# A change to a kernel

A Trainium2 kernel in raw Bass. Each change is traced through the code before it is run; then its result is given, and at the end why.

## The inputs

From the reference program:

~~~python
kernel_name = 'mk_audio_tower_d4_tok_audfeat512_r4_236fba'
~~~

The reference program's inputs, by name, type and shape:

~~~text
x: float32 [8, 375, 23]
L0_tok_W: float32 [128, 115]
L0_tok_b: float32 [128]
L0_tok_gamma: float32 [128]
L0_tok_beta: float32 [128]
L0_attn_conv_w: float32 [128, 1, 4]
L0_attn_conv_b: float32 [128]
L0_attn_Wq: float32 [512, 128]
L0_attn_Mk_W2: float32 [64, 128]
L0_attn_Mk_W1: float32 [512, 64]
L0_attn_Mv_W2: float32 [64, 128]
L0_attn_Mv_W1: float32 [512, 64]
L0_attn_Meta_W2: float32 [64, 128]
L0_attn_Meta_W1: float32 [8, 64]
L0_attn_Malpha_W2: float32 [64, 128]
L0_attn_Malpha_W1: float32 [8, 64]
L0_attn_Mvh_W2: float32 [64, 512]
L0_attn_Mvh_W1: float32 [512, 64]
L0_attn_normk_g: float32 [512]
L0_attn_normk_b: float32 [512]
L0_attn_normq_g: float32 [512]
L0_attn_normq_b: float32 [512]
L0_attn_out_W: float32 [128, 512]
L0_attn_out_b: float32 [128]
L0_ffn_gate_w: float32 [128, 16]
L0_ffn_gate_b: float32 [16]
L0_ffn_shared_w1: float32 [128, 192]
L0_ffn_shared_b1: float32 [192]
L0_ffn_shared_w2: float32 [96, 128]
L0_ffn_shared_b2: float32 [128]
L0_ffn_shared_act: float32 [5]
L0_ffn_expert_w1: float32 [16, 128, 192]
L0_ffn_expert_b1: float32 [16, 192]
L0_ffn_expert_w2: float32 [16, 96, 128]
L0_ffn_expert_b2: float32 [16, 128]
L0_ffn_expert_act: float32 [16, 5]
L1_attn_w_qkv: float32 [384, 128]
L1_attn_w_out: float32 [128, 128]
L1_attn_b_out: float32 [128]
L1_ffn_router_w: float32 [128, 8]
L1_ffn_router_b: float32 [8]
L1_ffn_w1: float32 [8, 128, 512]
L1_ffn_b1: float32 [8, 512]
L1_ffn_w2: float32 [8, 512, 128]
L1_ffn_b2: float32 [8, 128]
L2_attn_q_w: float32 [128, 128]
L2_attn_kv_w: float32 [256, 128]
L2_ffn_Wg: float32 [128, 8]
L2_ffn_W: float32 [8, 128, 512]
L2_ffn_V: float32 [8, 128, 512]
L2_ffn_W2: float32 [8, 512, 128]
L3_attn_q_w: float32 [128, 128]
L3_attn_q_b: float32 [128]
L3_attn_q_g: float32 [128]
L3_attn_q_beta: float32 [128]
L3_attn_q_mu: float32 [128]
L3_attn_q_var: float32 [128]
L3_attn_k_w: float32 [128, 128]
L3_attn_k_b: float32 [128]
L3_attn_k_g: float32 [128]
L3_attn_k_beta: float32 [128]
L3_attn_k_mu: float32 [128]
L3_attn_k_var: float32 [128]
L3_attn_v_w: float32 [128, 128]
L3_attn_v_b: float32 [128]
L3_attn_v_g: float32 [128]
L3_attn_v_beta: float32 [128]
L3_attn_v_mu: float32 [128]
L3_attn_v_var: float32 [128]
L3_attn_p_w: float32 [128, 128]
L3_attn_p_b: float32 [128]
L3_attn_p_g: float32 [128]
L3_attn_p_beta: float32 [128]
L3_attn_p_mu: float32 [128]
L3_attn_p_var: float32 [128]
L3_ffn_gate_w: float32 [8, 128]
L3_ffn_biases: float32 [8]
L3_ffn_w1: float32 [8, 128, 256]
L3_ffn_w3: float32 [8, 128, 256]
L3_ffn_w2: float32 [8, 256, 128]
L3_ffn_sw1: float32 [128, 256]
L3_ffn_sw3: float32 [128, 256]
L3_ffn_sw2: float32 [256, 128]
~~~

## The kernel

This version passes the check below. Parts that the changes do not touch are left out, as marked.

~~~python
from contextlib import ExitStack
import concourse.bass as bass
from concourse import mybir
F32 = mybir.dt.float32
BF16 = mybir.dt.bfloat16
U32 = mybir.dt.uint32
ALU = mybir.AluOpType
ACT = mybir.ActivationFunctionType
AX_X = mybir.AxisListType.X
P = 128
B, L = 8, 371
D = 128
T3 = 3
LP = T3 * P
# ... lines 15 to 25 left out
class Room:
    def __init__(self, memory):
        self.memory, self.taken = memory, 0
    def lay(self, shape):
        n = 1
        for x in shape[1:]:
            n *= x
        v = self.memory[0:shape[0], self.taken:self.taken + n]
        self.taken += n
        assert self.taken <= self.memory.shape[1], self.taken
        letters = "abcdef"[:len(shape) - 1]
        if len(shape) > 2:
            v = v.rearrange("p (" + " ".join(letters) + ") -> p " + " ".join(letters),
                            **{c: x for c, x in zip(letters[1:], shape[2:])})
        return v
class Core:
    def __init__(self, nc, ctx, W, out):
        self.nc, self.ctx, self.W, self.out = nc, ctx, W, out
        self.ps = ctx.enter_context(nc.psum_tensor("psum", [P, 8, 512], F32))
        self.h = self.sb("h", [P, (B + 1) * T3, D])
        self.ident = self.sb("ident", [P, P])
# ... lines 47 to 52 left out
        self.xT = self.sb("xT", [P, 2, LP])
        self.w_l03 = self.sb("w_l03", [P, 9 * 3 * 256])
        self.w_l1 = self.sb("w_l1", [P, 8 * 1024])
        self.w_l2 = self.sb("w_l2", [P, 8 * 1536])
# ... lines 57 to 71 left out
    def phase_sem(self, name):
        sem = self.phase_sems.enter_context(self.nc.semaphore(name))
# ... lines 74 to 86 left out
    def carve(self, shape, anew=False):
        if anew:
            self.scratch.taken = 0
        return self.scratch.lay(shape)
    def tile(self, b, t, rows=P):
        return self.h[0:rows, bass.ds(b * T3 + t, 1), :]
    def load(self, key, dst, src, after=None):
# ... lines 94 to 97 left out
    def weight(self, key, name, shape, broadcast=False, room=None):
        t = self.sb(name, shape)[:] if room is None else room.lay(shape)
# ... lines 100 to 106 left out
    def ln_stats(self, dve, pos, b, half, at=None):
        at = b if at is None else at
        n = b + 9 * pos
        for t in range(T3):
            i = dve.bn_stats(self.ln_st[:, half, t, :], self.tile(at, t).rearrange("p a d -> p (a d)"))
# ... lines 112 to 117 left out
        dve.tensor_scalar(self.ln_ve[:, half, :], self.ln_mv[:, half, :, 1], EPS, None, ALU.add).then_inc(self.ln_var, 1)
# ... lines 119 to 122 left out
    def ln_apply(self, dve, pos, b, half, at=None):
        n, at = b + 9 * pos, b if at is None else at
        dve.wait_ge(self.ln_rstd, n + 1)
        for t in range(T3):
            i = dve.tensor_scalar(self.xn[:, half, t, :], self.tile(at, t).rearrange("p a d -> p (a d)"),
# ... lines 128 to 130 left out
    def ln_transpose(self, pe, pos, b, half, bank=7):
# ... lines 132 to 134 left out
        for t in range(T3):
            i = pe.transpose(self.ps[:, bank, t * P:(t + 1) * P], self.xn[:, half, t, :], self.ident[:])
        i.then_inc(self.ln_tr, 1)
    def ln_copy(self, act, pos, b, half, used, bank=7):
        act.wait_ge(self.ln_tr, b + 9 * pos + 1)
        act.wait_ge(self.xT_used, used)
        act.copy(self.xT[:, half, :], self.ps[:, bank, 0:LP]).then_inc(self.ln_xT, 1)
def tdnn(k, key="tok"):
    ps, sem = k.ps, k.phase_sem
# ... lines 144 to 147 left out
    yn = k.carve([P, 2, LP])
# ... lines 149 to 155 left out
    def pe(eng):
# ... lines 157 to 163 left out
        with eng.Fori(0, B // 2) as i:
            for half in range(2):
                eng.wait_ge(normed, i * 2 + half + 1)
                eng.wait_ge(k.h_done, i * 2)
                for t in range(T3):
                    m = eng.transpose(ps[:, 2 + half, t * P:(t + 1) * P], yn[:, half, t * P:(t + 1) * P], k.ident[:])
# ... lines 170 to 184 left out
    def dve(eng):
# ... lines 186 to 194 left out
        eng.tensor_scalar(bn[:, 2:3], bn[:, 1:2], EPS, None, ALU.add).then_inc(steps, 1)
# ... lines 196 to 203 left out
        with eng.Fori(0, B // 2) as i:
            for half in range(2):
                eng.wait_ge(turned, i * 2 + half + 1)
                eng.tensor_copy(k.h[:, bass.ds((i * 2 + half) * T3, T3), :],
                                ps[:, 2 + half, 0:LP].rearrange("p (t d) -> p t d", t=T3)).then_inc(k.h_done, 1)
# ... lines 209 to 213 left out
def experts(k, pos, layer):
    ps, sem = k.ps, k.sem
# ... lines 216 to 229 left out
    after = None
    if layer == L3F and pos >= 6:
        after = 2
    if layer in (L1F, L2F) and pos >= 3:
        after = 1
    k.load(key, w1, k.W[key + "_w1"], after)
    k.load(key, w2, k.W[key + "_w2"], after)
    hid = k.carve([R, 2, FT, LP], anew=True)
# ... lines 238 to 242 left out
    if kind == "silu":
        gated = k.carve([R, 2, LP])
    if layer == L3F:
        sc, ms = k.carve([P, T3, E]), k.carve([P, T3, 8])
    if bias:
        cwT = k.carve([N, 2, LP])
    if kind == "swiglu5":
        gb, ub = k.carve([R, 2, LP]), k.carve([R, 2, LP])
        gc, uc, th, sg = k.carve([R, 2, LP]), k.carve([R, 2, LP]), k.carve([R, LP]), k.carve([R, LP])
# ... lines 252 to 259 left out
    steps, set_up = s("routing_steps"), s("set_up")
# ... lines 261 to 274 left out
    def pe(eng):
# ... lines 276 to 281 left out
        def turn_cw(b, half):
            eng.wait_ge(routed, b + 1)
            for t in range(T3):
                m = eng.transpose(ps[0:N, 0, t * P:(t + 1) * P], cw[:, half, t, :], k.ident[:])
# ... lines 286 to 335 left out
    def act(eng):
# ... lines 337 to 340 left out
        def copy_cwT(b, half):
            eng.wait_ge(cw_turned, b + 1)
            eng.copy(cwT[:, half, :], ps[0:N, 0, 0:LP]).then_inc(cwT_ready, 1)
# ... lines 344 to 359 left out
        with eng.Fori(0, B // 2) as i:
            for half in range(2):
# ... lines 362 to 367 left out
                for e in range(N):
                    turn = half * N + e
                    for f in range(FT):
# ... lines 371 to 377 left out
                        elif kind == "silu":
# ... lines 379 to 394 left out
    def dve(eng):
# ... lines 396 to 402 left out
        def largest(b):
# ... lines 404 to 409 left out
            else:
                step(eng.tensor_tensor(lg, lgp, gate_b.rearrange("p (t e) -> p t e", t=T3), ALU.add), 1, b)
# ... lines 412 to 423 left out
        def weigh(b, half):
            eng.tensor_copy(ixf, ix[:, :, 0:2])
            eng.wait_ge(exp, b + 1)
            if layer == L3F:
                step(eng.tensor_scalar(wk[:, :, 2:4], ex, 1.0, None, ALU.add), 4, b)
                step(eng.reciprocal(wk[:, :, 0:2], wk[:, :, 2:4]), 5, b)
                step(eng.tensor_tensor(wk[:, :, 2:3], wk[:, :, 0:1], wk[:, :, 1:2], ALU.add), 6, b)
                step(eng.reciprocal(wk[:, :, 3:4], wk[:, :, 2:3]), 7, b)
                step(eng.tensor_tensor(ex, wk[:, :, 0:2], wk[:, :, 3:4].to_broadcast([P, T3, 2]), ALU.mult), 8, b)
                wa, wb, n = ex[:, :, 0:1], ex[:, :, 1:2], 9
            else:
                step(eng.tensor_scalar(wk[:, :, 1:2], ex[:, :, 0:1], 1.0, None, ALU.add), 4, b)
# ... lines 436 to 438 left out
            eng.tensor_tensor(oh[:, 0], iota, ixf[:, :, 0:1].to_broadcast(sh), ALU.is_equal)
            step(eng.tensor_tensor(oh[:, 1], iota, ixf[:, :, 1:2].to_broadcast(sh), ALU.is_equal), n, b)
            eng.tensor_tensor(oh[:, 0], oh[:, 0], wa.to_broadcast(sh), ALU.mult)
            step(eng.tensor_tensor(oh[:, 1], oh[:, 1], wb.to_broadcast(sh), ALU.mult), n + 1, b)
            if bias:
                eng.wait_ge(cw_turned, b)
            step(eng.tensor_tensor(cw[:, half, :, 0:E], oh[:, 0], oh[:, 1], ALU.add), n + 2, b)
            if kind == "swiglu5":
                step(eng.tensor_tensor(cws[:, half], cw[:, half], half_scale.unsqueeze(1).to_broadcast([P, T3, N]),
# ... lines 448 to 454 left out
        def add(i, half, o):
# ... lines 456 to 458 left out
            for t in range(T3):
# ... lines 460 to 466 left out
                m = eng.scalar_tensor_tensor(dst, ps[0:r, 5 + n % 2, t * D:(t + 1) * D].unsqueeze(1), w, src, ALU.mult, ALU.add)
# ... lines 468 to 480 left out
        if kind == "swiglu5":
# ... lines 482 to 488 left out
            eng.tensor_tensor(lim[:, 4], lim[:, 1], lim[:, 3], ALU.add).then_inc(limits, 1)
# ... lines 490 to 495 left out
        with eng.Fori(0, B // 2) as i:
            for half in range(2):
                nb = i * 2 + half + 1
                k.ln_stats(eng, pos, nb, 1 - half)
                for e in range(N):
                    turn = half * N + e
                    for f in range(FT):
# ... lines 503 to 509 left out
                        elif kind == "swiglu5":
                            clip(e, c, half, 0)
                            clip(e, c, half, 1)
                            if e >= 1:
                                add(i, half, e - 1)
                            eng.wait_ge(tanhed, c + 1)
                            eng.wait_ge(ready, c)
                            eng.scalar_tensor_tensor(sg[:, 0:L], th[:, 0:L], 1.0, gc[:, turn % 2, 0:L], ALU.add, ALU.mult).then_inc(glued, 1)
# ... lines 518 to 520 left out
                            eng.scalar_tensor_tensor(hid[:, turn % 2, 0, 0:L], uc[:, turn % 2, 0:L],
                                                     scal[0:R, 5 * e + 2:5 * e + 3], sg[:, 0:L], ALU.add, ALU.mult).then_inc(ready, 1)
                    if e >= 1 and kind != "swiglu5":
                        for o in range(e - 1 + bias if e > 1 else 0, e + bias):
                            add(i, half, o)
# ... lines 526 to 531 left out
                for o in range(O - (2 if kind == "swiglu5" else 1), O):
                    add(i, half, o)
    def pool(eng):
        eng.wait_ge(k.h_done, 8 * (pos + 1))
        eng.iota(iota, [[0, T3], [1, E]], base=0, channel_multiplier=0, allow_small_or_imprecise_dtypes=True).then_inc(set_up, 1)
# ... lines 537 to 541 left out
def linear_attention(k, pos, layer):
    ps, key = k.ps, "l3a"
# ... lines 544 to 546 left out
    xs = k.carve([P, 3, LP], anew=True)
    kv = k.carve([P, 2, T3, D])
    mixed, o, proj = k.carve([P, D]), k.carve([P, LP]), k.carve([P, LP])
# ... lines 550 to 553 left out
    last, last_relu, back, set_up, rstd = s("p"), s("p_relu"), s("p_turned"), s("set_up"), s("rstd")
    def pe(eng):
        def batch(b, half):
# ... lines 557 to 560 left out
            for j in range(2):
                eng.wait_ge(relued, 3 * b + 2 + j)
                for t in range(T3):
                    m = eng.transpose(ps[0:ROWS[t], 3 + j, t * D:(t + 1) * D], xs[:, 1 + j, t * P:t * P + ROWS[t]], k.ident[:])
# ... lines 565 to 577 left out
            for t in range(T3):
                m = eng.transpose(ps[0:ROWS[t], 1, t * D:(t + 1) * D], proj[:, t * P:t * P + ROWS[t]], k.ident[:])
# ... lines 580 to 605 left out
    def dve(eng):
        def batch(b, half):
# ... lines 608 to 617 left out
            for t in range(T3):
                r = ROWS[t]
                m = eng.tensor_tensor(k.tile(b, t, r), k.tile(b, t, r), ps[0:r, 1, t * D:(t + 1) * D].unsqueeze(1), ALU.add)
# ... lines 621 to 626 left out
        eng.tensor_scalar(ve, c(4), EPS, None, ALU.add).then_inc(set_up, 1)
# ... lines 628 to 633 left out
        eng.tensor_tensor(cols[:, 2], cols[:, 1], c(2), ALU.add).then_inc(set_up, 1)
# ... lines 635 to 646 left out
def window_attention(k, pos, layer):
    ps, key = k.ps, "l1a"
    w = k.weight(key, key + "_w", [P, 3 * D])
    out_b = k.weight(key, key + "_out_b", [P, D], broadcast=True)
    qT, kT = k.carve([P, LP], anew=True), k.carve([P, P + LP])
# ... lines 652 to 654 left out
    mask, ident = k.carve([P, 64]).bitcast(BF16), k.carve([P, 64]).bitcast(BF16)
    scale = float(D) ** -0.5
    s = lambda name: k.phase_sem(f"{key}_{name}")
    set_up, projected, copied, vproj, vcopied = s("set_up"), s("qk"), s("qk_copied"), s("values"), s("values_copied")
# ... lines 659 to 661 left out
    def pe(eng):
        def batch(b, half):
            eng.wait_ge(k.ln_xT, b + 9 * pos + 1)
            eng.wait_ge(turned_copied, 2 * b)
            for j in range(2):
                eng.matmul(ps[:, j, 0:LP], w[:, j * D:(j + 1) * D], k.xT[:, half, :], start=True, stop=True).then_inc(projected, 1)
            eng.wait_ge(copied, 2 * b + 2)
            for t in range(T3):
# ... lines 670 to 672 left out
                m = eng.matmul(ps[:, 3 + t, P:2 * P], ident, mask, start=False, stop=True)
# ... lines 674 to 678 left out
            for n, bank, t, side in PLACES:
                eng.wait_ge(exped, 3 * b + 1 + t)
                m = eng.transpose(ps[:, bank, n % 2 * P if bank == 0 else t * P:(n % 2 if bank == 0 else t) * P + P],
                                  probs[:, t, side * P:(side + 1) * P], k.ident[:])
# ... lines 683 to 700 left out
    def act(eng):
        def batch(b, half):
            eng.wait_ge(projected, 2 * b + 1)
            eng.wait_ge(scored, b)
            eng.copy(qT, ps[:, 0, 0:LP]).then_inc(copied, 1)
# ... lines 706 to 715 left out
            eng.copy(pT[:, 2:5, :], ps[:, 1, 0:LP].rearrange("p (t q) -> p t q", t=T3)).then_inc(turned_copied, 1)
# ... lines 717 to 721 left out
    def dve(eng):
        def batch(b, half):
            eng.wait_ge(projected, 2 * b + 2)
            eng.wait_ge(vproj, b)
            eng.tensor_copy(kT[:, P:], ps[:, 1, 0:LP]).then_inc(copied, 1)
# ... lines 727 to 734 left out
            eng.tensor_copy(vo, ps[:, 2, 0:LP].rearrange("p (t d) -> p t d", t=T3)).then_inc(vcopied, 1)
# ... lines 736 to 743 left out
            for t in range(T3):
                r = ROWS[t]
                m = eng.scalar_tensor_tensor(k.tile(b, t, r), ps[0:r, 6, t * D:(t + 1) * D].unsqueeze(1), inv[0:r, t:t + 1],
                                             hb[0:r, half, t:t + 1, :], ALU.mult, ALU.add)
# ... lines 748 to 755 left out
    def pool(eng):
        eng.wait_ge(k.h_done, 8 * (pos + 1))
        k.ln_power(eng, pos, 0, 0)
        eng.tensor_copy(ident, k.ident[:]).then_inc(set_up, 1)
        eng.memset(mask, 0.0).then_inc(biased, 1)
        eng.wait_ge(biased, 1)
        eng.affine_select(out=mask, in_=mask, compare_op=ALU.is_ge, fill=-1e30, base=0,
                          pattern=[[-1, P]], channel_multiplier=1).then_inc(set_up, 1)
        k.weights_ready(eng, key)
        with eng.Fori(0, B // 2) as i:
            for half in range(2):
                b = i * 2 + half
                eng.wait_ge(k.h_done, i * 2 + 8 * (pos + 1))
                for t in range(T3):
                    m = eng.tensor_tensor(hb[:, half, t:t + 1, :], k.tile(b, t), out_b.unsqueeze(1), ALU.add)
# ... lines 771 to 773 left out
def crossed_attention(k, pos, layer):
    ps, key = k.ps, "l2a"
# ... lines 776 to 778 left out
    q, kT = k.carve([P, 2, 2, LP], anew=True), k.carve([P, 2, H, LP])
    v = k.carve([P, 2, T3, H, HV])
    nmax = k.carve([P, 2, T3, P])
    qm = k.carve([P, 2, LP])
    probs = k.carve([P, 3, 2, LP])
    oT = k.carve([P, 2, LP])
    inv, o = k.carve([P, T3, H]), k.carve([P, T3, HD, H])
    s = lambda name: k.phase_sem(f"{key}_{name}")
    set_up, projected, copied, v_copied = s("set_up"), s("projected"), s("qk_copied"), s("v_copied")
    scored, maxed, turned, augmented = s("scores"), s("max"), s("max_turned"), s("q_with_max")
    shifted, exped, mixed, scaled = s("shifted_scores"), s("exp"), s("mixed"), s("scaled")
# ... lines 790 to 793 left out
    def pe(eng):
        def project(i, half):
            u = 2 * i + half
            eng.wait_ge(k.ln_xT, u + 9 * pos + 1)
            for j in range(4):
# ... lines 799 to 802 left out
                eng.matmul(ps[:, j, 0:LP], w[:, j * P:(j + 1) * P], k.xT[:, half, :], start=True, stop=True).then_inc(projected, 1)
# ... lines 804 to 809 left out
        def attend(i, half):
# ... lines 811 to 826 left out
            for g in range(2):
                eng.wait_ge(maxed, ITEMS * u + 6 * g + 6)
                for t in range(T3):
                    m = eng.transpose(ps[:, 4 + g, t * P:(t + 1) * P], nmax[:, g, t, :], k.ident[:])
# ... lines 831 to 851 left out
            for g in range(2):
                eng.wait_ge(gathered, 2 * u + g + 1)
                for t in range(T3):
                    m = eng.transpose(ps[0:ROWS[t], 4 + g, t * P:(t + 1) * P], oT[:, g, t * P:t * P + ROWS[t]], k.ident[:])
# ... lines 856 to 867 left out
    def act(eng):
        def copies(i, half):
            eng.wait_ge(mixed, 2 * ITEMS * i)
            for j in range(4):
                eng.wait_ge(projected, (2 * i + half) * 5 + j + 1)
                if j < 2:
                    m = eng.copy(q[:, half, j, :], ps[:, j, 0:LP])
                else:
                    for n in range(4):
                        rows = slice(32 * n, 32 * n + 32)
                        m = eng.activation(kT[rows, half, 4 * (j - 2) + n, :], ps[rows, j, 0:LP], ACT.Identity, bias=ones[rows, 0:1])
# ... lines 879 to 902 left out
    def dve(eng):
# ... lines 904 to 914 left out
        def maxima(i, half):
# ... lines 916 to 923 left out
            for g in range(2):
                eng.wait_ge(turned, 2 * u + g + 1)
                eng.tensor_tensor(qm[:, g, :], q[:, half, g, :], ps[:, 4 + g, 0:LP], ALU.add).then_inc(augmented, 1)
        def finish(i, half):
# ... lines 928 to 932 left out
            for g in range(2):
                eng.wait_ge(out_turned, 2 * u + g + 1)
                for t in range(T3):
                    m = eng.reciprocal(inv[0:ROWS[t], t, 4 * g:4 * g + 4].unsqueeze(1), outputs(t, g)[:, HD:HD + 1, :])
                m.then_inc(scaled, 1)
            eng.wait_ge(scaled, 4 * u + 2)
            for g in range(2):
                for t in range(T3):
                    r = ROWS[t]
                    m = eng.tensor_tensor(o[0:r, t, :, 4 * g:4 * g + 4], outputs(t, g)[:, 0:HD, :],
                                          inv[0:r, t, 4 * g:4 * g + 4].unsqueeze(1).to_broadcast([r, HD, 4]), ALU.mult)
                m.then_inc(scaled, 1)
            eng.wait_ge(scaled, 4 * u + 4)
            for t in range(T3):
                r = ROWS[t]
                at = k.tile(i + (B // 2) * half, t, r)
                m = eng.tensor_tensor(at, at, o[0:r, t].rearrange("p d h -> p (d h)").unsqueeze(1), ALU.add)
# ... lines 950 to 972 left out
    def pool(eng):
        eng.wait_ge(k.h_done, 8 * (pos + 1))
        k.ln_power(eng, pos, 0, 0)
        with eng.Fori(0, B // 2) as i:
            k.ln_power(eng, pos, 2 * i + 1, 1)
            k.ln_power(eng, pos, 2 * i + 2, 0)
    return dict(pe=pe, act=act, dve=dve, pool=pool)
def delta_attention(k, pos, layer):
    ps, key = k.ps, "l0a"
    C, NC, NP = 64, LP // 64, 4
    DH = 64
    room = Room(k.w_l1)
    w_hid = k.weight(key, key + "_hid", [P, 2 * P], room=room)
    w_k = k.weight(key, key + "_wk", [DH, 2 * 256], room=room)
    w_q = k.weight(key, key + "_wq", [P, 2 * 256], room=room)
    w_v = k.weight(key, key + "_wv", [P, 2 * 256], room=room)
    w_gates = k.weight(key, key + "_gates", [P, 2 * 8], room=room)
    w_out = k.weight(key, key + "_out", [P, NP * D], room=room)
    out_b = k.weight(key, key + "_out_b", [P, D], broadcast=True, room=room)
    w_vv = k.weight(key, key + "_vv", [P, 4 * (P + DH)], room=room)
    conv = k.weight(key, key + "_conv", [P, 5], room=room)
    consts = k.weight(key, key + "_consts", [P, 3 * C + 4 * P], room=room)
    norms = room.lay([P, 4, 256])
    for par in range(2):
        k.load(key, norms[64 * par:64 * par + 64].rearrange("p a b -> p (a b)"), k.W[key + "_norms"][par].partition_broadcast(64))
    eye, before, future = (consts[:, j * C:(j + 1) * C] for j in range(3))
    c_before, c_behind, c_head, c_token = (consts[:, 3 * C + j * P:3 * C + (j + 1) * P] for j in range(4))
    K, Q, V = (k.carve([P, NC, NP, C], anew=j == 0) for j in range(3))
    dK, dQ, lat, Kdec = (k.carve([P, NC, NP, C]) for _ in range(4))
    xc, sK, sV, sB = (k.carve([P, LP]) for _ in range(4))
    hb = k.carve([P, T3, D])
    ssq, ve, rs = k.carve([P, 2, NC]), k.carve([P, 3, 4]), k.carve([P, 3, 4])
    z = k.carve([P, 3, NC, 8])
    zc = k.carve([P, NC, 8])
    e, m2e, la, coef, n2, rn = (k.carve([P, NC, NP]) for _ in range(6))
    cum = k.carve([P, 3, NC, NP])
    sums, wvv = k.carve([P, 2]), k.carve([P, C])
    tap = k.carve([P, 1])
    room2 = Room(k.w_l2)
# ... lines 1012 to 1020 stand in the diff
    gates, projected, kq_copied, v_copied = s("gates"), s("kqv"), s("kq_copied"), s("v_copied")
    sumsq, varred, rstd, normed = s("sumsq"), s("variance"), s("rstd"), s("k_steps")
    softened, clipped, logged, cumul, cumexp = s("softplus"), s("gate_steps"), s("log_decay"), s("cumulated"), s("cum_exp")
    norm_in, norm_out, pooled = s("k_norm_in"), s("k_norm"), s("pool_steps")
    turned, copied_a, copied_d = s("turned"), s("turned_act"), s("turned_dve")
    zsum, decays, raw, scaled, n_turned, x_ready = s("decay_sums"), s("decays"), s("raw_NP"), s("scaled_NP"), s("N_turned"), s("N_ready")
    squared, applied, xt_copied, level = s("squared"), s("R_product"), s("X_copied"), s("R_added")
    ks, rr_done, us, u_copied, new, y_copied, s_done = s("KS"), s("rhs_steps"), s("U"), s("U_copied"), s("new_state"), s("y_copied"), s("S_steps")
    out_done, biased = s("out"), s("h_biased")
    SU = 1 + 2 * NC
    def quads(eng, out, lhsT, rhs, start=True, stop=True):
        for h in (slice(0, 64), slice(64, 128)):
            for p in range(NP):
                m = eng.matmul(out(p)[h], lhsT(p)[h], rhs(p)[h], start=start, stop=stop)
        return m
    def wide(bank, n=2 * C):
        return ps[:, bank, 0:NP * n].rearrange("p (a b) -> p a b", a=NP)
    def until(eng, sem, value):
        if not isinstance(value, int) or value > 0:
            eng.wait_ge(sem, value)
    AHEAD = {(0, 0): "hidden", (0, 1): "gates", (1, 0): "chunk0", (1, 1): "chunk1", (2, 0): "sums",
             (2, 1): "variance", (3, 0): "norm", (3, 1): "shift", (4, 0): "length", (4, 1): "scale"}
    STEPS = list(AHEAD.values())
    def following(b, m):
        return (b, m + 1) if m < 2 else (b + 1, 0)
    def previous(b, m):
        return (b, m - 1) if m > 0 else (b - 1, 2)
    def pe(eng):
        def wait(sem, value):
            if not isinstance(value, int):
                k.wait_apart(eng, sem, value)
            elif value > 0:
                eng.wait_ge(sem, value)
        def ahead(bt, mt, step):
            t = 3 * bt + mt
            if step == "hidden" and mt == 0:
                until(eng, conved, 4 * bt + 4)
                until(eng, decays, 2 * t)
                until(eng, varred, t)
                eng.matmul(ps[:, 4, 0:LP], w_hid[:, 0:P], xc, start=True, stop=True)
                eng.matmul(ps[:, 7, 0:LP], w_hid[:, P:], xc, start=True, stop=True).then_inc(hid, 1)
            if step == "gates":
                if mt == 0:
                    wait(act_hid, 2 * bt + 1)
                    eng.matmul(ps[0:64, 4, 0:LP], wvv[64:128], sV[64:128], start=True, stop=True).then_inc(vproj, 1)
                elif mt == 2:
                    wait(k.ln_xT, 9 * pos + bt + 2)
                    wait(varred, t)
                else:
                    wait(varred, t)
# ... lines 1071 to 1075 left out
            if step in ("chunk0", "chunk1"):
                c = 2 * mt + int(step[-1])
                if step == "chunk0":
                    wait(act_hid, 2 * bt + 2)
                    wait(decays, 2 * t)
                    wait(clipped, 5 * t + 2)
                else:
                    wait(kq_copied, bt * NC + c)
                    wait(v_copied, bt * NC + c)
                for par in range(2):
                    h, cols = slice(64 * par, 64 * par + 64), slice(256 * par, 256 * par + 256)
                    eng.matmul(ps[h, 4, 0:256], sK[0:64, c * C:(c + 1) * C], w_k[:, cols], start=True, stop=True)
                    eng.matmul(ps[h, 4, 256:512], xc[:, c * C:(c + 1) * C], w_q[:, cols], start=True, stop=True)
                    i = eng.matmul(ps[h, 7, 0:256], sV[:, c * C:(c + 1) * C], w_v[:, cols], start=True, stop=True)
                i.then_inc(projected, 1)
            if step == "sums":
                c = 2 * mt
                until(eng, kq_copied, 2 * t + 2)
                until(eng, v_copied, 2 * t + 2)
                for j in range(2):
                    i = eng.matmul(ps[:, 7, 2 * j:2 * j + 2], c_token, ssq[:, j, c:c + 2], start=True, stop=True)
                i.then_inc(sumsq, 1)
                until(eng, logged, t + 1)
                for j, m_ in enumerate((c_before, c_behind, c_head)):
                    i = eng.matmul(ps[:, 4, 8 * j:8 * j + 8], m_, la[:, c:c + 2].rearrange("p a b -> p (a b)"), start=True, stop=True)
                i.then_inc(cumul, 1)
        def prepare(b, m):
            t = 3 * b + m
            for x in range(2):
                c = 2 * m + x
                n = b * NC + c
                if x == 0:
                    until(eng, pooled, 4 * t + 4)
                    until(eng, normed, 10 * t + 10)
                    wait(level, 10 * t)
                    wait(xt_copied, 10 * t)
                cp = lambda arr: lambda p: arr[:, c, p, :]
                quads(eng, lambda p: wide(x)[:, p, 0:C], cp(K), cp(dK))
                quads(eng, lambda p: wide(x)[:, p, C:], cp(Q), lambda p: eye)
                quads(eng, lambda p: wide(2 + x)[:, p, 0:C], cp(K), lambda p: eye)
                quads(eng, lambda p: wide(2 + x)[:, p, C:], cp(Q), cp(dQ)).then_inc(turned, 1)
            until(eng, cumexp, t + 1)
            if m == 1:
                until(eng, k.h_done, b + 8 * (pos + 1))
            for x in range(2):
                z_at = ps[:, 4, x * 256:x * 256 + 256]
                eng.matmul(z_at, c_behind, lat[:, 2 * m + x].rearrange("p a b -> p (a b)"), start=True, stop=False)
                eng.matmul(z_at, ident, mask, start=False, stop=True).then_inc(zsum, 1)
            for x in range(2):
                n = b * NC + 2 * m + x
                wait(copied_a, n + 1)
                wait(copied_d, n + 1)
# ... lines 1128 to 1149 stand in the diff
            kq, xr = lambda lo: lambda p: KQ[:, m, x, p, lo:lo + C], lambda p: Rt[:, m, x, p, :]
            if j % 3 == 0:
                wait(s_done, SU * b + 1 + 2 * (2 * m + x))
                quads(eng, lambda p: wide(5, C)[:, p, :], kq(0), lambda p: S[:, p, :]).then_inc(ks, 1)
            elif j % 3 == 1:
                wait(rr_done, 2 * n + 2)
                quads(eng, lambda p: wide(5, C)[:, p, :], xr, lambda p: rr[:, p, :]).then_inc(us, 1)
            else:
                wait(u_copied, n + 1)
# ... lines 1159 to 1165 stand in the diff
        k.weights_ready(eng, key)
        eng.wait_ge(k.h_done, 8 * (pos + 1))
        for j in range(4):
            at = j * (P + DH)
            m = eng.matmul(ps[:, 6, 0:DH], w_vv[:, at:at + P], w_vv[:, at + P:at + P + DH], start=(j == 0), stop=(j == 3))
        m.then_inc(set_up, 1)
        k.ln_transpose(eng, pos, 0, 0)
        eng.wait_ge(set_up, 9)
        def output(b):
            eng.wait_ge(y_copied, b * NC + NC)
            for t in range(T3):
                for p in range(NP):
                    i = eng.matmul(ps[:, 4, t * D:(t + 1) * D], yT[:, p, t * P:(t + 1) * P], w_out[:, p * D:(p + 1) * D],
                                   start=(p == 0), stop=(p == NP - 1))
            i.then_inc(out_done, 1)
        def batch(b, first=False):
            for m in range(3):
                prepare(b, m)
                for lv in range(6):
                    for x in range(2):
                        square(b, m, lv, x)
                        if (lv, x) in AHEAD:
                            ahead(*following(b, m), AHEAD[lv, x])
                    if not (first and m == 0):
                        state(*previous(b, m), lv)
                if m == 0 and not first:
                    output(b - 1)
                if m == 0:
                    until(eng, varred, 3 * b + 2)
                    k.ln_transpose(eng, pos, b + 1, 0)
        for step in STEPS:
            ahead(0, 0, step)
        batch(0, first=True)
        with eng.Fori(1, B) as b:
            batch(b)
        for j in range(6):
            state(B - 1, 2, j)
        eng.wait_ge(cumexp, 3 * B + 1)
        output(B - 1)
    def act(eng):
        def ahead(bt, mt, step):
            t = 3 * bt + mt
            if step == "hidden" and mt == 0:
                until(eng, hid, bt + 1)
                eng.activation(sK[0:64], ps[0:64, 4, 0:LP], ACT.Silu)
                eng.activation(sV[64:128], ps[64:128, 4, 0:LP], ACT.Silu)
                eng.activation(sB, ps[:, 7, 0:LP], ACT.Silu).then_inc(act_hid, 1)
            if step == "gates":
                if mt == 0:
                    until(eng, vproj, bt + 1)
                    eng.activation(sV[0:64], ps[0:64, 4, 0:LP], ACT.Silu).then_inc(act_hid, 1)
                cs = slice(2 * mt, 2 * mt + 2)
                until(eng, gates, t + 1)
                until(eng, clipped, 5 * t)
                eng.activation(z[:, 0, cs], ps[:, 7, 0:16].rearrange("p (a b) -> p a b", a=2), ACT.Abs).then_inc(softened, 1)
                until(eng, softened, 3 * t + 1)
                eng.activation(z[:, 1, cs], z[:, 0, cs], ACT.Exp, scale=-1.0).then_inc(softened, 1)
                until(eng, softened, 3 * t + 2)
                eng.activation(z[:, 2, cs], z[:, 1, cs], ACT.Ln, bias=1.0).then_inc(softened, 1)
            if step in ("chunk0", "chunk1"):
                c = 2 * mt + int(step[-1])
                until(eng, projected, bt * NC + c + 1)
                until(eng, new, 2 * t - 4)
                until(eng, normed, 10 * t)
                for j, dst in enumerate((K, Q)):
                    at = ps[:, 4, j * 256:(j + 1) * 256]
                    junk = (sq[:, c % 2], Kdec[:, c])[j]
                    eng.activation(junk.rearrange("p a b -> p (a b)"), at, ACT.Square, accum_out=ssq[:, j, c:c + 1])
                    i = eng.copy(dst[:, c].rearrange("p a b -> p (a b)"), at)
                i.then_inc(kq_copied, 1)
            if step == "sums":
                until(eng, cumul, t + 1)
                until(eng, s_done, SU * bt + 4 * mt - 12 if mt else 0)
                eng.activation(cum[:, :, 2 * mt:2 * mt + 2], ps[:, 4, 0:24].rearrange("p (a b c) -> p a b c", a=3, b=2), ACT.Exp).then_inc(cumexp, 1)
        def prepare(b, m):
            for x in range(2):
                n = b * NC + 2 * m + x
                eng.wait_ge(turned, n + 1)
                eng.copy(BQ[:, x], wide(x)).then_inc(copied_a, 1)
            for x in range(2):
                eng.wait_ge(zsum, b * NC + 2 * m + 2)
# ... lines 1247 to 1253 stand in the diff
            x = j // 3
            n = b * NC + 2 * m + x
# ... lines 1256 to 1267 stand in the diff
        eng.copy(wvv[64:128], ps[64:128, 6, 0:DH]).then_inc(set_up, 1)
        def batch(b, first=False):
            for m in range(3):
                prepare(b, m)
                for lv in range(6):
# ... lines 1273 to 1281 stand in the diff
                        state(*previous(b, m), lv)
                if m == 0:
                    k.ln_copy(eng, pos, b + 1, 0, b + 1 + 8 * pos)
        for step in STEPS:
            ahead(0, 0, step)
        batch(0, first=True)
        with eng.Fori(1, B) as b:
            batch(b)
        for j in range(6):
            state(B - 1, 2, j)
    def dve(eng):
        def per_token(arr):
            return arr.unsqueeze(3).to_broadcast([P, 2, NP, C])
        def convolve(b):
            until(eng, k.ln_xT, b + 9 * pos + 1)
            until(eng, projected, b * NC)
            x_ = k.xT[:, 0, :]
            eng.tensor_scalar(xc, x_, tap[:, 0:1], conv[:, 4:5], ALU.mult, ALU.add).then_inc(conved, 1)
            for j in range(1, 4):
                until(eng, conved, 4 * b + j)
                eng.scalar_tensor_tensor(xc[:, j:], x_[:, 0:LP - j], conv[:, 3 - j:4 - j], xc[:, j:], ALU.mult, ALU.add).then_inc(conved, 1)
            until(eng, conved, 4 * b + 4)
            eng.sem_inc(k.xT_used, 1)
        def ahead(bt, mt, step):
            t = 3 * bt + mt
            cs = slice(2 * mt, 2 * mt + 2)
            if step in ("chunk0", "chunk1"):
                c = 2 * mt + int(step[-1])
                if step == "chunk0":
                    at = ps[:, 7, 0:16].rearrange("p (a b) -> p a b", a=2)
                    until(eng, softened, 3 * t + 1)
                    eng.tensor_scalar(zc[:, cs, 0:4], at[:, :, 0:4], 0.0, None, ALU.max).then_inc(clipped, 1)
                    eng.tensor_scalar(zc[:, cs, 4:8], at[:, :, 4:8], 0.0, None, ALU.min).then_inc(clipped, 1)
                    until(eng, softened, 3 * t + 3)
                    until(eng, clipped, 5 * t + 2)
                    until(eng, cumul, t)
                    eng.tensor_tensor(la[:, cs], zc[:, cs, 4:8], z[:, 2, cs, 4:8], ALU.subtract).then_inc(logged, 1)
                    eng.tensor_tensor(e[:, cs], zc[:, cs, 0:4], z[:, 2, cs, 0:4], ALU.add).then_inc(clipped, 1)
                    until(eng, clipped, 5 * t + 3)
                    eng.tensor_scalar(m2e[:, cs], e[:, cs], -0.2, None, ALU.mult).then_inc(clipped, 1)
                    until(eng, clipped, 5 * t + 4)
                    eng.tensor_scalar(e[:, cs], e[:, cs], 0.1, None, ALU.mult).then_inc(clipped, 1)
                until(eng, projected, bt * NC + c + 1)
                eng.tensor_copy(V[:, c].rearrange("p a b -> p (a b)"), ps[:, 7, 0:256]).then_inc(v_copied, 1)
            if step == "sums":
                until(eng, sumsq, t + 1)
                eng.tensor_scalar(ve[:, mt], ps[:, 7, 0:4], 1.0 / 512, EPS, ALU.mult, ALU.add).then_inc(varred, 1)
            if step == "norm":
                until(eng, rstd, t + 1)
                for j, arr in enumerate((K, Q)):
                    for c in range(2 * mt, 2 * mt + 2):
                        at = arr[:, c].rearrange("p a b -> p (a b)")
                        i = eng.scalar_tensor_tensor(at, at, rs[:, mt, 2 * j + c % 2:2 * j + c % 2 + 1], norms[:, 2 * j, :], ALU.mult, ALU.mult)
                    i.then_inc(normed, 1)
            if step == "shift":
                for j, arr in enumerate((K, Q)):
                    until(eng, normed, 10 * t + 1 + j if j == 0 else 10 * t + 2)
                    at = arr[:, cs].rearrange("p c a d -> p c (a d)")
                    eng.tensor_tensor(at, at, norms[:, 2 * j + 1, :].unsqueeze(1).to_broadcast([P, 2, 256]), ALU.add).then_inc(normed, 1)
            if step == "length":
                until(eng, normed, 10 * t + 4)
                eng.tensor_tensor(sq, K[:, cs], K[:, cs], ALU.mult).then_inc(normed, 1)
                until(eng, normed, 10 * t + 5)
                eng.tensor_reduce(n2[:, cs], sq, AX_X, ALU.add).then_inc(normed, 1)
                until(eng, normed, 10 * t + 6)
                eng.tensor_scalar(n2[:, cs], n2[:, cs], 1e-24, None, ALU.max).then_inc(norm_in, 1)
            if step == "scale":
                until(eng, norm_out, t + 1)
                eng.tensor_tensor(K[:, cs], K[:, cs], per_token(rn[:, cs]), ALU.mult).then_inc(normed, 1)
                until(eng, cumexp, t + 1)
                eng.tensor_tensor(coef[:, cs], m2e[:, cs], cum[:, 0, cs], ALU.mult).then_inc(normed, 1)
                until(eng, normed, 10 * t + 8)
                eng.tensor_tensor(Kdec[:, cs], K[:, cs], per_token(cum[:, 1, cs]), ALU.mult).then_inc(normed, 1)
                eng.sem_inc(normed, 1)
        def prepare(b, m):
            for x in range(2):
                n = b * NC + 2 * m + x
                eng.wait_ge(turned, n + 1)
                eng.tensor_copy(KQ[:, m, x], wide(2 + x)).then_inc(copied_d, 1)
            for x in range(2):
                n = b * NC + 2 * m + x
# ... lines 1363 to 1372 stand in the diff
            n = b * NC + c
            if c == 0 and j == 0:
                until(eng, new, n)
                until(eng, s_done, SU * b)
                eng.memset(S, 0.0).then_inc(s_done, 1)
            if j % 3 == 0:
                eng.wait_ge(ks, n + 1)
                eng.tensor_tensor(tmp, wide(5, C), coef[:, c].unsqueeze(2).to_broadcast([P, NP, C]), ALU.mult).then_inc(rr_done, 1)
                eng.wait_ge(rr_done, 2 * n + 1)
                eng.wait_ge(us, n)
                eng.tensor_tensor(rr, tmp, V[:, c], ALU.add).then_inc(rr_done, 1)
# ... lines 1384 to 1389 stand in the diff
        eng.wait_ge(k.h_done, 8 * (pos + 1))
        k.ln_stats(eng, pos, 0, 0)
        k.ln_apply(eng, pos, 0, 0)
        k.weights_ready(eng, key)
        eng.tensor_scalar(tap, conv[:, 3:4], 1.0, None, ALU.add)
        eng.tensor_copy(mask.rearrange("p (a b) -> p a b", a=NP), future.unsqueeze(1).to_broadcast([P, NP, C]))
        eng.tensor_copy(ident, k.ident[:]).then_inc(set_up, 1)
        eng.tensor_reduce(sums[0:DH, 0:1], w_k[:], AX_X, ALU.add).then_inc(set_up, 1)
        eng.tensor_reduce(sums[:, 1:2], w_q[:], AX_X, ALU.add).then_inc(set_up, 1)
        eng.wait_ge(set_up, 5)
        eng.tensor_scalar(sums[0:DH, 0:1], sums[0:DH, 0:1], 1.0 / 512, None, ALU.mult).then_inc(set_up, 1)
        eng.tensor_scalar(sums[:, 1:2], sums[:, 1:2], 1.0 / 512, None, ALU.mult).then_inc(set_up, 1)
# ... lines 1402 to 1408 stand in the diff
            for t in range(T3):
                r = ROWS[t]
                i = eng.tensor_tensor(k.tile(b, t, r), hb[0:r, t:t + 1, :], ps[0:r, 4, t * D:(t + 1) * D].unsqueeze(1), ALU.add)
            i.then_inc(k.h_done, 1)
        def batch(b, first=False):
            for m in range(3):
                prepare(b, m)
                for lv in range(6):
# ... lines 1417 to 1423 stand in the diff
                        state(*previous(b, m), lv)
                    if m == 0 and lv == 1:
                        k.ln_stats(eng, pos, b + 1, 0)
                    if m == 0 and lv == 5:
                        k.ln_apply(eng, pos, b + 1, 0)
                if m == 0 and not first:
                    finish(b - 1)
                if m == 1:
                    convolve(b + 1)
        convolve(0)
        for step in STEPS:
            ahead(0, 0, step)
        batch(0, first=True)
        with eng.Fori(1, B) as b:
            batch(b)
        for j in range(6):
            state(B - 1, 2, j)
        finish(B - 1)
    def pool(eng):
        def spread(arr):
            return arr.unsqueeze(3).to_broadcast([P, 2, NP, C])
        def const(arr):
            return arr.unsqueeze(1).unsqueeze(1).to_broadcast([P, 2, NP, C])
        def ahead(bt, mt):
            t = 3 * bt + mt
            cs = slice(2 * mt, 2 * mt + 2)
            until(eng, logged, t + 1)
            until(eng, new, 2 * t - 4)
            eng.tensor_tensor(lat[:, cs], spread(la[:, cs]), const(before), ALU.mult).then_inc(pooled, 1)
            until(eng, varred, t + 1)
            eng.tensor_tensor(rs[:, mt], ve[:, mt], k.neghalf[:, 0:4], ALU.pow).then_inc(rstd, 1)
            until(eng, clipped, 5 * t + 5)
            eng.tensor_tensor(dK[:, cs], spread(m2e[:, cs]), const(eye), ALU.mult).then_inc(pooled, 1)
            until(eng, norm_in, t + 1)
            eng.tensor_tensor(rn[:, cs].rearrange("p a b -> p (a b)"), n2[:, cs].rearrange("p a b -> p (a b)"), k.neghalf[:, 0:8],
                              ALU.pow).then_inc(norm_out, 1)
            until(eng, cumexp, t + 1)
            eng.tensor_tensor(dQ[:, cs], spread(cum[:, 0, cs]), const(eye), ALU.mult).then_inc(pooled, 1)
            until(eng, v_copied, 2 * t + 2)
            eng.tensor_tensor(V[:, cs], V[:, cs], spread(e[:, cs]), ALU.mult).then_inc(pooled, 1)
        def batch(b, first=False):
# ... lines 1465 to 1468 left out
            for t in range(T3):
                i = eng.tensor_tensor(hb[:, t:t + 1, :], k.tile(b, t), out_b.unsqueeze(1), ALU.add)
# ... lines 1471 to 1480 left out
def emit(nc, W, out, active):
    with ExitStack() as ctx:
# ... lines 1483 to 1523 left out
        def _(pool):
            pool.memset(k.ident[:], 1.0).then_inc(k.const_ready, 1)
            pool.wait_ge(k.const_ready, 1)
            pool.memset(k.neghalf[:], -0.5)
            pool.affine_select(out=k.ident[:], in_=k.ident[:], compare_op=ALU.is_equal, fill=0.0, base=0,
# ... lines 1529 to 1534 left out
def laid_out_delta(q):
# ... lines 1536 to 1554 left out
    diag = lambda m: np.kron(np.eye(2), m)
# ... lines 1556 to 1558 left out
def laid_out(a):
# ... lines 1560 to 1591 left out
    r["l3a_heads"] = np.kron(np.eye(8, dtype=np.float32), np.ones((16, 16), np.float32))
# ... lines 1593 to 1611 left out
~~~

## The check

Each version is built for the chip and then run in the instruction-level simulator with its race detector on. The run must end, and the outputs must be finite and agree with the reference within bounds. A version can fail by a data race, a semaphore race, a deadlock, NaN or inf, wrong values, a read of memory that it has not written, or a refusal by the build. The simulator fills memory that was never written with NaN and refuses most reads of bytes that still belong to an earlier tile.

## Change 1, to the kernel above

~~~diff
--- before.py
+++ after.py
@@ -1012,9 +1012,11 @@
     def lay(*shape):
         return room2.lay([P] + list(shape))
     KQ, Rt, PT = lay(3, 2, NP, 2 * C), lay(3, 2, NP, C), lay(3, 2, NP, C)
-    BQ, DT, XX = lay(2, NP, 2 * C), lay(2, NP, C), lay(2, NP, 2 * C)
-    S, rr, tmp, U, yT = lay(NP, C), lay(NP, C), lay(NP, C), lay(NP, C), lay(NP, LP)
-    sq = lay(2, NP, C)
+    BQ, DT = lay(2, NP, 2 * C), lay(2, NP, C)
+    XX = lay(2, 2, NP, P)
+    rr, tmp, U = lay(NP, C), lay(NP, C), lay(NP, C)
+    S, yT = room.lay([P, NP, C]), room.lay([P, NP, LP])
+    sq = room.lay([P, 2, NP, C])
     mask, ident = lay(NP * C // 2).bitcast(BF16), lay(P // 2).bitcast(BF16)
     s = lambda name: k.phase_sem(f"{key}_{name}")
     set_up, conved, hid, act_hid, vproj = s("set_up"), s("conv"), s("hid"), s("hid_silu"), s("vh_hid")
@@ -1128,22 +1130,25 @@
                 quads(eng, lambda p: wide(x)[:, p, :], lambda p: KQ[:, m, x, p, 0:C], lambda p: BQ[:, x, p, :]).then_inc(raw, 1)
             for x in range(2):
                 wait(scaled, 2 * (b * NC + 2 * m + x) + 2)
-                quads(eng, lambda p: wide(2 + x, C)[:, p, :], lambda p: XX[:, x, p, 0:C], lambda p: eye).then_inc(n_turned, 1)
+                for p in range(NP):
+                    i = eng.matmul(wide(2 + x)[:, p, :], XX[:, x, 0, p, :], k.ident[:], start=True, stop=True)
+                i.then_inc(n_turned, 1)
         def square(b, m, lv, x):
-            n, done = b * NC + 2 * m + x, b * 30 + m * 10 + x + 1
+            n, t = b * NC + 2 * m + x, 3 * b + m
             if lv == 0:
                 wait(x_ready, n + 1)
             else:
-                wait(xt_copied, done + (lv - 1) * 2)
-            if lv >= 2:
-                wait(level, done + (lv - 2) * 2)
-            X, Xt, R_ = (lambda p: XX[:, x, p, C:]), (lambda p: XX[:, x, p, 0:C]), (lambda p: Rt[:, m, x, p, :])
+                wait(xt_copied, 10 * t + 2 * (lv - 1) + x + 1)
+                until(eng, level, 10 * t + 2 * (lv - 1) + x)
+                for p in range(NP):
+                    i = eng.matmul(ps[:, 6, x * 256 + p * C:x * 256 + (p + 1) * C], XX[:, x, 1, p, :], Rt[:, m, x, p, :],
+                                   start=True, stop=True)
+                i.then_inc(applied, 1)
             if lv < 5:
-                quads(eng, lambda p: wide(2 + x)[:, p, 0:C], X, Xt)
-                q = quads(eng, lambda p: wide(2 + x)[:, p, C:], Xt, X)
-                q.then_inc(squared, 1)
-            if lv > 0:
-                quads(eng, lambda p: wide(x, C)[:, p, :], X, R_).then_inc(applied, 1)
+                for j in range(2):
+                    for p in range(NP):
+                        i = eng.matmul(wide(2 * x + j)[:, p, :], XX[:, x, 1 - j, p, :], XX[:, x, j, p, :], start=True, stop=True)
+                i.then_inc(squared, 1)
         def state(b, m, j):
             x = j // 3
             n = b * NC + 2 * m + x
@@ -1159,7 +1164,7 @@
                 wait(y_copied, n)
                 for p in range(NP):
                     for h in (slice(0, 64), slice(64, 128)):
-                        at = wide(6, C)[h, p, :]
+                        at = ps[h, 5, 256 + p * C:256 + (p + 1) * C]
                         eng.matmul(at, S[h, p, :], KQ[h, m, x, p, C:], start=True, stop=False)
                         eng.matmul(at, U[h, p, :], PT[h, m, x, p, :], start=False, stop=True)
                 quads(eng, lambda p: wide(5, C)[:, p, :], lambda p: Kdec[:, 2 * m + x, p, :], lambda p: U[:, p, :]).then_inc(new, 1)
@@ -1247,7 +1252,7 @@
                 eng.activation(DT[:, x], wide_z(x), ACT.Exp).then_inc(decays, 1)
             for x in range(2):
                 eng.wait_ge(n_turned, b * NC + 2 * m + x + 1)
-                eng.copy(XX[:, x, :, C:], wide(2 + x, C)).then_inc(x_ready, 1)
+                eng.copy(XX[:, x, 1], wide(2 + x)).then_inc(x_ready, 1)
         def wide_z(x):
             return ps[:, 4, x * 256:x * 256 + 256].rearrange("p (a b) -> p a b", a=NP)
         def state(b, m, j):
@@ -1256,12 +1261,6 @@
             if j % 3 == 1:
                 eng.wait_ge(us, n + 1)
                 eng.copy(U, wide(5, C)).then_inc(u_copied, 1)
-            elif j % 3 == 2:
-                eng.wait_ge(new, n + 1)
-                c = 2 * m + x
-                if c == 0:
-                    until(eng, out_done, b)
-                eng.copy(yT[:, :, c * C:(c + 1) * C], wide(6, C)).then_inc(y_copied, 1)
         eng.wait_ge(k.h_done, 8 * (pos + 1))
         k.ln_copy(eng, pos, 0, 0, 8 * pos)
         eng.wait_ge(set_up, 1)
@@ -1273,9 +1272,7 @@
                     for x in range(2):
                         if lv < 5:
                             eng.wait_ge(squared, b * 30 + m * 10 + lv * 2 + x + 1)
-                            if lv > 0:
-                                eng.wait_ge(applied, b * 30 + m * 10 + (lv - 1) * 2 + x + 1)
-                            eng.copy(XX[:, x], wide(2 + x)).then_inc(xt_copied, 1)
+                            eng.copy(XX[:, x], ps[:, 2 * x:2 * x + 2, :].rearrange("p j (a b) -> p j a b", a=NP)).then_inc(xt_copied, 1)
                         if (lv, x) in AHEAD:
                             ahead(*following(b, m), AHEAD[lv, x])
                     if not (first and m == 0):
@@ -1363,10 +1360,13 @@
                 eng.wait_ge(raw, n + 1)
                 eng.wait_ge(decays, n + 1)
                 eng.wait_ge(applied, b * 30 + m * 10)
-                eng.tensor_tensor(XX[:, x, :, 0:C], wide(x)[:, :, 0:C], DT[:, x], ALU.mult)
+                eng.tensor_tensor(Rt[:, m, x], wide(x)[:, :, 0:C], DT[:, x], ALU.mult)
                 eng.tensor_tensor(PT[:, m, x], wide(x)[:, :, C:], DT[:, x], ALU.mult).then_inc(scaled, 1)
                 eng.wait_ge(scaled, 2 * n + 1)
-                eng.tensor_tensor(Rt[:, m, x], XX[:, x, :, 0:C], eye.unsqueeze(1).to_broadcast([P, NP, C]), ALU.add).then_inc(scaled, 1)
+                for h in range(2):
+                    at = slice(C * h, C * h + C)
+                    eng.tensor_copy(XX[at, x, 0, :, at], Rt[at, m, x])
+                eng.tensor_tensor(Rt[:, m, x], Rt[:, m, x], eye.unsqueeze(1).to_broadcast([P, NP, C]), ALU.add).then_inc(scaled, 1)
         def state(b, m, j):
             x = j // 3
             c = 2 * m + x
@@ -1384,6 +1384,9 @@
             elif j % 3 == 2:
                 at = SU * b + 1 + 2 * c
                 eng.wait_ge(new, n + 1)
+                if c == 0:
+                    until(eng, out_done, b)
+                eng.tensor_copy(yT[:, :, c * C:(c + 1) * C], ps[:, 5, 256:512].rearrange("p (a b) -> p a b", a=NP)).then_inc(y_copied, 1)
                 eng.tensor_tensor(S, S, cum[:, 2, c].unsqueeze(2).to_broadcast([P, NP, C]), ALU.mult).then_inc(s_done, 1)
                 eng.wait_ge(s_done, at + 1)
                 eng.tensor_tensor(S, S, wide(5, C), ALU.add).then_inc(s_done, 1)
@@ -1402,7 +1405,8 @@
         eng.wait_ge(set_up, 7)
         eng.tensor_scalar(w_k[:], w_k[:], sums[0:DH, 0:1], None, ALU.subtract).then_inc(set_up, 1)
         eng.tensor_scalar(w_q[:], w_q[:], sums[:, 1:2], None, ALU.subtract).then_inc(set_up, 1)
-        eng.wait_ge(set_up, 9)
+        eng.memset(XX, 0.0).then_inc(set_up, 1)
+        eng.wait_ge(set_up, 10)
         def finish(b):
             eng.wait_ge(out_done, b + 1)
             eng.wait_ge(biased, b + 1)
@@ -1417,7 +1421,8 @@
                     for x in range(2):
                         if lv > 0:
                             eng.wait_ge(applied, b * 30 + m * 10 + (lv - 1) * 2 + x + 1)
-                            eng.tensor_tensor(Rt[:, m, x], Rt[:, m, x], wide(x, C), ALU.add).then_inc(level, 1)
+                            at = ps[:, 6, x * 256:(x + 1) * 256].rearrange("p (a b) -> p a b", a=NP)
+                            eng.tensor_tensor(Rt[:, m, x], Rt[:, m, x], at, ALU.add).then_inc(level, 1)
                         if (lv, x) in AHEAD:
                             ahead(*following(b, m), AHEAD[lv, x])
                     if not (first and m == 0):
~~~

### Trace

1. The hunks in order.
   - Layout: `XX` becomes (2, 2, NP, P) in `room2`. `S`, `yT` and `sq` move to `room` (`w_l1`).
   - PE prepare: the N transpose becomes four 128-wide matmuls into bank 2+x, using `k.ident`.
   - PE `square`: squares go to banks 2x and 2x+1, products to bank 6 at x*256, with a new `level` value and the product issued first.
   - PE `state`: y moves from bank 6 to bank 5, columns 256:512.
   - ACT: prepare copies to `XX[:, x, 1]`. The j%3==2 branch is removed. The square copy reads two banks and drops its `applied` wait.
   - DVE prepare: N goes to `Rt`, then to the diagonal blocks of `XX`, then eye is added in place.
   - DVE `state`: gains the y copy and its `out_done` wait.
   - DVE set-up: memset of `XX`, `set_up` to 10. The level add reads bank 6.

2. Space. `room2` (12288 columns): KQ 3072, Rt 1536, PT 1536, BQ 1024, DT 512, XX 2048, rr/tmp/U 768, mask 128, ident 64 = 10688. `room` (8192): 256+512+512+512+16+512+128+768+5+704+1024 = 4949, plus S 256, yT 1536, sq 512 = 7253. Both fit.

3. Is the algebra the same? Old X was the C: half and old Xt the 0:C half; now j=1 is X and j=0 is Xt. Old first square: lhsT X, rhs Xt into 0:C; new j=0: `XX[:, x, 1]` with `XX[:, x, 0]`. The j=1 square swaps them, as before. The product uses lhsT `XX[:, x, 1]` and `Rt`, as before. Block-diagonal operands with K=128 give both heads at once, and each product or transpose keeps zero off-diagonal blocks. The ACT copy takes `ps[:, 2x:2x+2, :]` as [P,2,4,128], matching `XX[:, x]` and `wide(2*x+j)`. Equal.

4. Who fills the off-diagonals before the first read? `eng.memset(XX, 0.0)` writes all of it, and DVE waits `set_up` 10 before `batch`. `tensor_copy(XX[at, x, 0, :, at], Rt[at, m, x])` fills the two 64x64 diagonals, shapes [64,4,64] both sides with the same start partition. `XX[:, x, 1]` is written whole by ACT from a fully written bank. No unwritten byte is read.

5. `set_up` counts: PE 1, ACT 1, DVE ident 1, reductions 2 = 5; scales = 7; subtractions = 9; memset = 10. PE still waits 9. Can the memset stand in for something PE needs? DVE passed `wait_ge(set_up, 5)`, which already needs PE's and ACT's increments. The remaining ones come from one FIFO engine, so the ninth is the `w_q` subtraction. PE needs the memset only at n_turned, after `scaled`. Closed.

6. DVE prepare. `Rt` is written, then `PT` with `scaled`; `wait_ge(scaled, 2*n + 1)` covers the read-after-write from `Rt`, since ordered completion puts `Rt` before `PT`. The copies read `Rt`, then the in-place add writes it and increments to 2n+2. The write follows reads of earlier instructions of the same strict FIFO engine; the Trainium skill's Vector page says the next op does not start until the pipe empties, with an exception for ops not held. That exception lets a start come early, but an in-order reader still runs ahead of a later writer whose own first access is the same read stream. The stale-data warning concerns read-after-write, and no later op reads these outputs unwaited: PE waits `scaled` 2n+2, the increment of a later DVE instruction than the copies.
   Is the old PE read of `Rt[:, m, x]` (state, j%3==1) over? Batch b-1, m is consumed during the next m; `raw` for (b, m) comes later on PE. Closed.

7. Bank 0..3 schedule, t=0. Prepare writes 0..3. `copied_a` and `copied_d` precede raw (banks 0, 1) and n_turned (2, 3). Square (0,0) waits `x_ready` 1 and writes 0, 1: the DVE reads of both ended, since PE waited `scaled` 4 in the n_turned loop. Square (0,1) waits `x_ready` 2, after ACT's reads of banks 2 and 3. Square (1,0) waits `xt_copied` 1, (1,1) waits 2, (4,1) waits 8. The last copy makes 10, which the next prepare waits for as `xt_copied` 10t; `level` 10t is also waited. For t=3b+m in the loop the `xt_copied` and `level` numbers shift by 10t.

8. ACT dropped its `applied` wait before overwriting `XX[:, x]`. Does `squared` cover the product's read? In `square` the product matmuls are issued before the squares, and the skill's TensorE page says MATMULs start and complete in program order; `squared` sits on the last. At lv 5 there is no square: the next `XX` writer is DVE, which waits `applied` 10t. ACT's next write waits n_turned. Closed.

9. Bank 6 is shared by both x. Could PE write the x=1 half while DVE reads x=0? PE waits `level` 10t+2(lv-1)+x: for (1,1) it is 10t+1, exactly the (1,0) addition done; for (2,0) it is 10t+2. So every DVE read ends before the next product, and the previous `Rt` addition is included. DVE waits the matching `applied` value before reading. The set-up read of bank 6 by ACT is inside `set_up` 9.
   Deadlock? (3,1) waits for DVE's level (3,0), which follows DVE state(2) waiting `new`; PE issued that in its state(2) already. (5,1) waits for level (5,0), behind "scale" at (4,1), which needs `norm_out` and `cumexp`, fed by PE work at (2,0). No cycle.

10. Bank 5 now holds y. At j=2 PE waits `u_copied` n+1, so ACT's read of U is over, and DVE's read for tmp ended before `rr_done` 2n+2. The y groups close before the `new` quads start, so the clearing of written bits hurts no open sum. DVE reads y and then the S update after `new` n+1. The next KS waits `s_done` SU*b+1+2c, which follows both reads on DVE; for c=0 it needs the memset of S, later still. Closed.

11. What did the removed ACT branch also order? `y_copied` from ACT implied that ACT had read bank 4 before `output(b - 1)` wrote it. Those reads: the decays precede `x_ready`; chunk reads are covered by `kq_copied`; the `cum` Exp for t=3b+1 is at (2,0). DVE waits `cumexp` t+1 in "scale" at (4,1), before state 5 increments `y_copied`. So the new `y_copied` still implies it. The tail has its own `cumexp` 3B+1 wait. U being overwritten: ACT waits `us` n+1, a PE matmul later than the previous `new`. `yT` reuse: DVE waits `out_done` b at c=0; `output(b-1)` is issued at the end of m=0, state(b,0,2) runs in m=1. No cycle.

12. `S`, `yT`, `sq` in `w_l1` sit beside the phase's weights. The next load of that memory waits by code left out. The phase's last `h_done` on DVE follows the last use of all three, and `w_out` there had to be guarded until the same end. The left-out lines decide the rest.

13. Legality. The memset has four contiguous free dimensions, the ACT copy three. Fp32 matmuls write 128 or 64 columns within one bank. PE's `until(eng, level, ...)` uses a plain wait on an expression, as other PE waits do. Nothing is refused on the printed lines.

14. No fault stands. The riskiest new access is the shared bank 6, closed by `until(eng, level, 10 * t + 2 * (lv - 1) + x)`; next is bank 4 under `output`, closed by the `cumexp` wait in "scale". The forecast is a pass, with small doubt over the unseen loads and PE wait registers.

Verdict before the run: it passes the check (chance of passing: 86 in 100).

### Result

The version failed with a data race.

~~~text
RaceCondition: Single-core race (core 0)
WRITE(w_l2) without proper synchronization with prior op READ(w_l2) which is DVE instruction #73, but this WRITE is only synchronized with DVE instructions through #72.
Prior Instruction I-8294 : DVE TensorCopy wait:S[l0a_scaled_NP]>=1 out=[dt.float32@w_l2_set+7680:[[12288, 64], [128, 4], [1, 64]]] in=[dt.float32@w_l2_set+3072:[[12288, 64], [1, 256]]] 
Current Instruction I-8296 : DVE TensorTensor out=[dt.float32@w_l2_set+3072:[[12288, 128], [1, 256]]] in=[dt.float32@w_l2_set+3072:[[12288, 128], [1, 256]], dt.float32@w_l1_set+3221:[[8192, 128], [0, 4], [1, 64]]] op=AluOpType.add  update:S[l0a_scaled_NP]++1
~~~

## Trying a fix

The prior op, DVE #73, is the `h = 0` `tensor_copy` in DVE `prepare`, at n = 0: it reads 64 partitions of `Rt` (column 3072 of `w_l2`) into `XX` (column 7680). The current op adds `eye` in place over the same `Rt`. The only wait between them and `Rt`'s first write is `scaled` 2n+1, signalled by `PT`, so it vouches for DVE only through #72. Neither copy signals anything that the add waits for. The change set this off by staging N in `Rt`; step 6 wrongly let queue order cover the write after read. A repair needs a wait or an explicit drain after both copies, or no early reader of `Rt`. Computing each diagonal block straight from `wide(x)` and `DT` removes the readers and needs no new count. No other printed line shows this slip.

~~~diff
--- before.py
+++ after.py
@@ -1362,9 +1362,9 @@
                 eng.wait_ge(applied, b * 30 + m * 10)
                 eng.tensor_tensor(Rt[:, m, x], wide(x)[:, :, 0:C], DT[:, x], ALU.mult)
+                for h in range(2):
+                    at = slice(C * h, C * h + C)
+                    eng.tensor_tensor(XX[at, x, 0, :, at], wide(x)[at, :, 0:C], DT[at, x], ALU.mult)
                 eng.tensor_tensor(PT[:, m, x], wide(x)[:, :, C:], DT[:, x], ALU.mult).then_inc(scaled, 1)
                 eng.wait_ge(scaled, 2 * n + 1)
-                for h in range(2):
-                    at = slice(C * h, C * h + C)
-                    eng.tensor_copy(XX[at, x, 0, :, at], Rt[at, m, x])
                 eng.tensor_tensor(Rt[:, m, x], Rt[:, m, x], eye.unsqueeze(1).to_broadcast([P, NP, C]), ALU.add).then_inc(scaled, 1)
         def state(b, m, j):
~~~

`Rt` now has no reader before the `eye` add, and its first write is still covered by `scaled` 2n+1. The diagonal products use the same operands as before, so the values stay equal. They stand before `PT`, whose increment follows them, and PE waits for 2n+2. No count or space changes. The half-partition reads of PSUM and `DT` start together. The remaining risk is a second race hidden by this early stop, most likely in the moved buffers or shared banks. Chance of passing: 82 in 100.

The patched version passed the check.

The run confirms that the race is gone and that nothing behind it fails the check; the patched version was not run on a chip. The patch cures the fault, since nothing reads `Rt` between its first write and the `eye` add. It gives up staging the `XX` blocks through `Rt`: both diagonal blocks are multiplied a second time from `wide(x)` and `DT`. No further place needs mending in the printed lines.

## Why change 1 failed

The deciding rule comes from the message: the checker wants a wait or an explicit drain for a write after a read even within the Vector engine. Before the change the `eye` add read `XX` and wrote `Rt`, so no DVE read of `Rt` stood directly before it.

On a chip, the Vector page's model says an instruction is held when its first SBUF input starts in another quadrant than the last one read. The h=1 copy reads from partition 64 and the add from partition 0, so the add starts after both copies finish. By that model only the checker objects; this was not run on a chip.

The trace in hindsight. Step 6 reached the exact pair and closed it wrongly: "The write follows reads of earlier instructions of the same strict FIFO engine". It took issue order as enough, and added, without support, that "an in-order reader still runs ahead of a later writer". The Trainium skill's Vector page calls the drain a start-to-start gap and not a data-visibility fence.

The step also invoked the exception for instructions that are not held without testing it. The quadrants, 2 for the h=1 copy and 0 for the add, show that this add is held. That bears on a chip and not on the semaphore order that the race detector counts.

Step 14 then named bank 6 as the riskiest access and left this pair out. The patched version passed with the bank 6 and bank 4 ordering untouched.

To carry over. When an edit turns a buffer into scratch that is read and then overwritten by the same Vector queue, look for an increment on the last reader, or on a later compute instruction of that queue, and a wait for it before the overwrite, or for an explicit drain there; the race detector does not accept the Vector queue's order for a write after a read.
